# A change to a kernel

A Trainium2 kernel in Tile. Each change is traced through the code before it is run; then its result is given, and at the end why.

## The kernel

This version passes the check below.

~~~python
from collections import deque
from contextlib import ExitStack
import concourse.bass as bass
import concourse.tile as tile
from concourse import bass_isa, mybir
from concourse._compat import with_exitstack
F32 = mybir.dt.float32
I32 = mybir.dt.int32
U8 = mybir.dt.uint8
U16 = mybir.dt.uint16
BF16 = mybir.dt.bfloat16
AF = mybir.ActivationFunctionType
ALU = mybir.AluOpType
AX = mybir.AxisListType
PSUM = bass.MemoryType.PSUM
DRAM = bass.MemoryType.DRAM
P = 128
D = 256
H = 128
LA = 2
CH = 512
ALPHA = 0.01
BETA = 1.0 - ALPHA
LN_EPS = 1e-5
COS_EPS = 1e-4
TINY = 1e-37
MAGIC = 1597463007.0
@with_exitstack
def gnn_stack(ctx: ExitStack, tc: tile.TileContext, a: dict, N: int, out: bass.AP):
    nc = tc.nc
    NT = (N + P - 1) // P
    NP = NT * P
    NB = (NP + CH - 1) // CH
    LASTP = N - (NT - 1) * P
    assert LASTP == P - 1
    def bw(b):
        return min(CH, NP - b * CH)
    def tiles_of(b):
        return range(4 * b, min(4 * b + 4, NT))
    const = ctx.enter_context(tc.tile_pool(name="const", bufs=1))
    big = ctx.enter_context(tc.tile_pool(name="big", bufs=1))
    wts = ctx.enter_context(tc.tile_pool(name="wts", bufs=1))
    cols = ctx.enter_context(tc.tile_pool(name="cols", bufs=2))
    mpool = ctx.enter_context(tc.tile_pool(name="mpool", bufs=2))
    work = ctx.enter_context(tc.tile_pool(name="work", bufs=2))
    dram = ctx.enter_context(tc.tile_pool(name="dram", bufs=1, space=DRAM))
    ps_o = ctx.enter_context(tc.tile_pool(name="ps_o", bufs=5, space=PSUM))
    ps_b = ctx.enter_context(tc.tile_pool(name="ps_b", bufs=3, space=PSUM))
    def bank(name):
        return ps_b.tile([P, CH], F32, tag="pb", name=name)
    engines = mybir.EngineType
    start = tc.manual_schedule(
        engines={engines.PE, engines.Activation, engines.DVE, engines.Pool}
    )
    start.__enter__()
    ones = const.tile([P, P], F32, name="ones")
    nc.vector.memset(ones, 1.0)
    turned = bank("turned")
    for _ in range(8):
        nc.tensor.matmul(turned[:, :P], ones, ones, start=True, stop=True)
    count = const.tile([P, P], F32, name="count")
    nc.vector.memset(count[:, 0:1], 1.0)
    n = 1
    while n < P:
        nc.vector.tensor_scalar(
            count[:, n : 2 * n], count[:, :n], float(n), None, ALU.add
        )
        n *= 2
    part = const.tile([P, P], F32, name="part")
    nc.vector.memset(part, 1.0 / (4 * P))
    for k in range(4):
        nc.tensor.matmul(turned[:, :P], count, part, start=(k == 0), stop=(k == 3))
    ident = const.tile([P, P], F32, name="ident")
    nc.vector.tensor_tensor(ident, turned[:, :P], count, ALU.is_equal)
    V = [
        [big.tile([P, D + 1], F32, name=f"v{i}_{t}") for t in range(NT)]
        for i in range(2)
    ]
    FT = [big.tile([P, 2, CH], F32, name=f"ft{g}") for g in range(NB)]
    mask_d = [dram.tile([P, NT * bw(b)], U8, name=f"mask_d{b}") for b in range(NB)]
    s_d = [dram.tile([1, bw(b)], F32, name=f"s_d{b}") for b in range(NB)]
    a_d = {k: dram.tile([1, 4 * P], F32, name=f"a_d{k}") for k in ("1", "3a", "3b", "3c")}
    t_d = {
        k: [dram.tile([P, 4 * H + 1], F32, name=f"t{k}_d{p}") for p in range(NT // 2)]
        for k in ("0", "2")
    }
    x_d = {
        k: [dram.tile([P, D], F32, name=f"x{k}_d{t}") for t in range(NT)]
        for k in ("2", "3c")
    }
    def load(name, shape, src, pool=wts, tag=None):
        t = pool.tile(shape, F32, tag=tag or name, name=name)
        nc.sync.dma_start(t, src)
        return t
    def load_w(name, pool=wts, tag=None):
        src = a[name].rearrange("(h p) n -> p h n", p=P)
        return load("w_" + name, [P, 2, a[name].shape[1]], src, pool, tag)
    w = {}
    def rsqrt(dst, v, n):
        g = cols.tile([P, n], I32, tag="rs_g", name="rs_g")
        nc.vector.tensor_scalar(g, v.bitcast(I32), -0.5, MAGIC, ALU.mult, ALU.add)
        y = g.bitcast(F32)
        vh = cols.tile([P, n], F32, tag="rs_v", name="rs_v")
        nc.vector.tensor_scalar(vh, v, -0.5, None, ALU.mult)
        for k in range(3):
            q = cols.tile([P, n], F32, tag="rs_q", name="rs_q")
            nc.vector.tensor_tensor(q, y, y, ALU.mult)
            nc.vector.tensor_tensor(q, q, vh, ALU.mult)
            z = dst if k == 2 else cols.tile([P, n], F32, tag="rs_y", name="rs_y")
            nc.vector.scalar_tensor_tensor(z, q, 1.5, y, ALU.add, ALU.mult)
            y = z
    def times(wt, v):
        pr = bank("pr")
        for f in range(2):
            for h in range(2):
                nc.tensor.matmul(
                    pr[:, 2 * f : 2 * f + 2],
                    wt[:, h, f * P : (f + 1) * P],
                    v[:, 2 * h : 2 * h + 2],
                    start=(h == 0),
                    stop=(h == 1),
                )
        return pr[:, :4]
    def gat_rows(key, wt, v):
        c = wts.tile([P, 4], F32, tag="wa", name="wa")
        nc.scalar.copy(
            c.rearrange("p (i f) -> p f i", i=2),
            times(wt, v).rearrange("p (f i) -> p f i", i=2),
        )
        yield
        pr = bank("prt")
        nc.tensor.transpose(pr[:4, :P], c, ident)
        rt = wts.tile([4, P], F32, tag="rt", name="rt")
        nc.scalar.copy(rt, pr[:4, :P])
        nc.sync.dma_start(a_d[key].rearrange("o (c n) -> (o c) n", n=P), rt)
        tag = {"3b": "row_1", "3c": "row_3a"}.get(key, "row_" + key)
        r = wts.tile([P, 2, D], F32, tag=tag, name="row_" + key)
        nc.sync.dma_start(
            r.rearrange("p i n -> p (i n)"),
            a_d[key].rearrange("o n -> (o n)").partition_broadcast(P),
        )
        w["row_" + key] = r
    def load_a(key):
        return load("a_" + key, [P, 4], a["a_" + key])
    def setup1():
        w["1"] = load_w("l1_w")
        wt = load_w("l1_wt", wts, "scratch0")
        v = load_a("1")
        yield
        yield from gat_rows("1", wt, v)
    def setup2():
        wq = load_w("l2_wq", wts, "scratch1")
        wk = load_w("l2_wk", wts, "scratch2")
        bq = load("bq", [P, 2], a["l2_bq"])
        w["v"] = load_w("l2_wvt")
        bv = wts.tile([P, D], F32, tag="bv", name="bv")
        nc.sync.dma_start(bv, a["l2_bv"].partition_broadcast(P))
        w["bv"] = bv
        yield
        pg = bank("pg")
        for f in range(2):
            for h in range(2):
                nc.tensor.matmul(
                    pg[:, f * D : (f + 1) * D],
                    wq[:, h, f * P : (f + 1) * P],
                    wk[:, h, :],
                    start=(h == 0),
                    stop=(h == 1),
                )
        G = wts.tile([P, 2, D], F32, tag="G", name="G")
        nc.scalar.copy(G.rearrange("p s d -> p (s d)"), pg)
        yield
        pu = bank("pu")
        for f in range(2):
            for h in range(2):
                nc.tensor.matmul(
                    pu[:, f : f + 1],
                    wk[:, h, f * P : (f + 1) * P],
                    bq[:, h : h + 1],
                    start=(h == 0),
                    stop=(h == 1),
                )
        u = wts.tile([P, 2], F32, tag="u", name="u")
        nc.scalar.copy(u, pu[:, :2])
        w["G"], w["u"] = G, u
    def setup3a():
        w0t = load_w("l3_w0t", wts, "scratch1")
        w1 = load_w("l3_w1", wts, "scratch2")
        w1t = load_w("l3_w1t", wts, "scratch0")
        v = load_a("3a")
        yield
        pw = bank("pw")
        for f in range(2):
            for h in range(2):
                nc.tensor.matmul(
                    pw[:, f * D : (f + 1) * D],
                    w0t[:, h, f * P : (f + 1) * P],
                    w1[:, h, :],
                    start=(h == 0),
                    stop=(h == 1),
                )
        w01 = wts.tile([P, 2, D], F32, tag="w01", name="w01")
        nc.scalar.copy(w01.rearrange("p s d -> p (s d)"), pw)
        w["3a"] = w01
        yield
        c = wts.tile([P, 4], F32, tag="w1a", name="w1a")
        nc.scalar.copy(c, times(w1t, v))
        yield
        yield from gat_rows("3a", w0t, c)
    def setup3(key, n, tag):
        w[key] = load_w(f"l3_w{n}", wts, tag)
        wt = load_w(f"l3_w{n}t", wts, "scratch1")
        v = load_a(key)
        yield
        yield from gat_rows(key, wt, v)
    def setups():
        for g in (setup1(), setup2(), setup3a()):
            yield from g
            yield
    xTs = {}
    def load_xT(g):
        wd = bw(g)
        xT = work.tile([P, 2, CH], F32, tag="x4k", name="xT", bufs=2)
        src = a["xT"].rearrange("(h p) n -> p h n", p=P)
        if g == 0:
            for q, c in ((nc.scalar, 0), (nc.sync, D)):
                q.dma_start(xT[:, :, c : c + D], src[:, :, c : c + D])
        else:
            nc.sync.dma_start(xT[:, :, :wd], src[:, :, g * CH : g * CH + wd])
        xTs[g] = xT
    def load_x(g):
        for t in tiles_of(g):
            nc.sync.dma_start(V[0][t][:, :D], a["x"][t * P : (t + 1) * P, :])
    def prep0(g):
        wd = bw(g)
        xT = xTs[g]
        ts_ = tiles_of(g)
        ss = cols.tile([P, 2, 4], F32, tag="ss", name="ss")
        if len(ts_) < 4:
            nc.vector.memset(ss, 1.0)
        qks = []
        def squares(k):
            for i in range(2):
                s = qks[k][:, i * H : (i + 1) * H]
                c = ss[:, i, k : k + 1]
                jk = work.tile([P, H], F32, tag=f"sq{i}", name=f"sq{i}", bufs=1)
                if g < 2 and i == 1:
                    nc.vector.tensor_tensor_reduce(
                        jk, s, s, 1.0, 0.0, ALU.mult, ALU.add, c
                    )
                else:
                    nc.scalar.activation(jk, s, AF.Square, accum_out=c)
        for k, t in enumerate(ts_):
            pm = bank("pqk")
            for h in range(2):
                nc.tensor.matmul(
                    pm[:, : 2 * H],
                    xT[:, h, k * P : (k + 1) * P],
                    w["qk"][:, h, :],
                    start=(h == 0),
                    stop=(h == 1),
                )
            tag, bufs = ("y", 6) if g % 2 else ("qk", 4)
            qk = work.tile([P, 2 * H], F32, tag=tag, name="qk", bufs=bufs)
            if g in (1, 2):
                nc.scalar.copy(qk, pm[:, : 2 * H])
            else:
                nc.vector.tensor_copy(qk, pm[:, : 2 * H])
            qks.append(qk)
            if g == 0:
                squares(k)
        yield
        if g > 0:
            for k in range(len(ts_)):
                squares(k)
            yield
        sf = ss.rearrange("p i k -> p (i k)")
        nc.vector.tensor_scalar(sf, sf, COS_EPS * COS_EPS, None, ALU.max)
        rn = cols.tile([P, 8], F32, tag="rn", name="rn")
        rsqrt(rn, sf, 8)
        if g == 1:
            yield
        for k in range(len(ts_)):
            for i in (1, 0):
                s = qks[k][:, i * H : (i + 1) * H]
                c = rn[:, 4 * i + k : 4 * i + k + 1]
                if i == 0:
                    nc.scalar.mul(s, s, c)
                else:
                    nc.vector.tensor_scalar(s, s, c, None, ALU.mult)
        yield
        for i in (1, 0):
            pt = bank("pqkT")
            for k, t in enumerate(ts_):
                s = qks[k][:, i * H : (i + 1) * H]
                nc.tensor.transpose(pt[:, k * P : (k + 1) * P], s, ident)
            if i == 1 and g == 0:
                nc.vector.tensor_copy(FT[g][:, i, :wd], pt[:, :wd])
            else:
                nc.scalar.copy(FT[g][:, i, :wd], pt[:, :wd])
    masks = {}
    def new_mask(b):
        return mpool.tile([P, NT * CH], U8, tag="mask", name="mask")
    def mask(b, j, n=1):
        wd = bw(b)
        return masks[b][:, j * wd : (j + n) * wd]
    def fetch_mask(b):
        m = new_mask(b)
        nc.sync.dma_start(m[:, : NT * bw(b)], mask_d[b])
        return m
    adj_sum = {}
    stages = {}
    adj_order = deque((b, j) for b in range(NB) for j in range(0, NT, 2))
    def load_adj():
        if not adj_order:
            return
        b, j = adj_order.popleft()
        wd = bw(b)
        st = work.tile([P, 2 * CH], I32, tag="stage", name="stage", bufs=3)
        src = a["adj_a"][b] if wd == CH else a["adj_z"]
        nc.sync.dma_start(st[:, : 2 * wd], src[:, j * wd : (j + 2) * wd])
        stages[b, j] = st
    def take_adj(b, j):
        wd = bw(b)
        st = stages.pop((b, j))[:, : 2 * wd]
        if b == 0 and j < 8:
            nc.vector.tensor_scalar(mask(b, j, 2), st, 0, None, ALU.is_gt)
        else:
            t_ = work.tile([P, 2 * CH], BF16, tag="a", name="pos", bufs=3)
            nc.scalar.activation(t_[:, : 2 * wd], st, AF.Relu)
            nc.scalar.activation(mask(b, j, 2), t_[:, : 2 * wd], AF.Sign)
        if j == 0:
            acc = work.tile([P, CH], I32, tag="u", name="acc", bufs=2)
            adj_sum[b] = acc[:, :wd]
            nc.vector.tensor_tensor(adj_sum[b], st[:, :wd], st[:, wd:], ALU.add)
        else:
            acc = adj_sum[b]
            for h in range(2):
                nc.vector.tensor_tensor(
                    acc, acc, st[:, h * wd : (h + 1) * wd], ALU.add
                )
    anyadj = {}
    def sum_adj(b):
        wd = bw(b)
        acc = adj_sum.pop(b)
        af = work.tile([P, CH], F32, tag="e", name="af", bufs=5)
        nc.vector.tensor_copy(af[:, :wd], acc)
        n = len(tiles_of(b))
        pa = bank("pasum")
        for k in range(n):
            nc.tensor.transpose(
                pa[:, k * P : (k + 1) * P], af[:, k * P : (k + 1) * P], ident
            )
        am = cols.tile([P, 4], F32, tag="am0", name="am0")
        nc.vector.tensor_reduce(
            am[:, :n], pa[:, :wd].rearrange("p (k q) -> p k q", q=P), AX.X, ALU.add
        )
        nc.vector.tensor_scalar(am[:, :n], am[:, :n], 0.0, 0.5, ALU.is_gt, ALU.mult)
        anyadj[b] = am
    def masked(b, j, t_):
        wd = bw(b)
        e = work.tile([P, CH], F32, tag="e", name="e", bufs=5)
        nc.vector.scalar_tensor_tensor(
            e[:, :wd], t_[:, :wd], 0.0, mask(b, j), ALU.add, ALU.mult
        )
        return e
    def weights0(b, j):
        wd = bw(b)
        if j % 2 == 0:
            take_adj(b, j)
            load_adj()
        ps = bank("ps")
        nc.tensor.matmul(
            ps[:, :wd],
            FT[j // 4][:, 0, (j % 4) * P : (j % 4 + 1) * P],
            FT[b][:, 1, :wd],
            start=True,
            stop=True,
        )
        t_ = work.tile([P, CH], F32, tag="a", name="ex", bufs=3)
        nc.scalar.activation(t_[:, :wd], ps[:, :wd], AF.Exp)
        return masked(b, j, t_)
    gq = {}
    def block2(b):
        wd = bw(b)
        g = work.tile([P, 2, CH], F32, tag="x4k", name="gT", bufs=2)
        for o in range(2):
            pm = bank("pgq")
            for h in range(2):
                nc.tensor.matmul(
                    pm[:, :wd],
                    w["G"][:, h, o * P : (o + 1) * P],
                    FT[b][:, h, :wd],
                    start=(h == 0),
                    stop=(h == 1),
                )
            nc.scalar.activation(
                g[:, o, :wd], pm[:, :wd], AF.Identity, bias=w["u"][:, o : o + 1]
            )
            yield
        gm = cols.tile([P, 2], F32, tag="gm", name="gm")
        nc.vector.tensor_reduce(
            gm, g[:, :, :wd], AX.X, ALU.max, apply_absolute_value=True
        )
        nc.vector.tensor_tensor(gm, gm, gm, ALU.mult)
        g1 = cols.tile([P, 1], F32, tag="g1", name="g1")
        nc.vector.tensor_tensor(g1, gm[:, 0:1], gm[:, 1:2], ALU.add)
        yield
        pn = bank("pn")
        nc.tensor.matmul(pn[:, :1], ones, g1, start=True, stop=True)
        yield
        n2 = cols.tile([P, 1], F32, tag="n2", name="n2")
        nc.vector.tensor_scalar(n2, pn[:, :1], TINY, None, ALU.max)
        off = cols.tile([P, 1], F32, tag="off", name="off")
        rsqrt(off, n2, 1)
        nc.vector.tensor_tensor(off, off, n2, ALU.mult)
        nc.vector.tensor_scalar(off, off, -1.0, 80.0, ALU.mult, ALU.add)
        nc.vector.tensor_scalar(off, off, 0.0, None, ALU.min)
        gq[b] = g, off
    def weights2(b, j):
        wd = bw(b)
        g, off = gq[b]
        ps = bank("ps")
        for h in range(2):
            nc.tensor.matmul(
                ps[:, :wd],
                FT[j // 4][:, h, (j % 4) * P : (j % 4 + 1) * P],
                g[:, h, :wd],
                start=(h == 0),
                stop=(h == 1),
            )
        t_ = work.tile([P, CH], F32, tag="a", name="ex", bufs=3)
        nc.scalar.activation(
            t_[:, :wd], ps[:, :wd], AF.Exp, bias=off, scale=1.0 / D**0.5
        )
        return masked(b, j, t_)
    class Gat:
        def __init__(self, key):
            self.row = w["row_" + key]
            self.sd = cols.tile([P, 2, NT], F32, tag="sd", name="sd")
            self.th = cols.tile([P, NT], F32, tag="th", name="th")
            self.rh = cols.tile([P, NT], F32, tag="rh", name="rh")
            self.nrh = cols.tile([P, NT], F32, tag="nrh", name="nrh")
            self.u = {}
        def scores(self, t, x):
            for i in range(2):
                jk = work.tile([P, D], F32, tag="ejunk", name="ejunk", bufs=2)
                nc.vector.tensor_tensor_reduce(
                    jk,
                    x,
                    self.row[:, i, :],
                    1.0,
                    0.0,
                    ALU.mult,
                    ALU.add,
                    self.sd[:, i, t : t + 1],
                )
        def shift(self, n):
            mx = cols.tile([P, 2], F32, tag="mx", name="mx")
            nc.vector.tensor_reduce(mx, self.sd[:, :, :n], AX.X, ALU.max)
            am = cols.tile([P, 2], F32, tag="am", name="am")
            nc.gpsimd.partition_all_reduce(am, mx, P, bass_isa.ReduceOp.max)
            self.nd = cols.tile([P, 1], F32, tag="nd", name="nd")
            self.nc = cols.tile([P, 1], F32, tag="ncs", name="ncs")
            self.ub = cols.tile([P, 1], F32, tag="ub", name="ub")
            nc.vector.tensor_scalar(self.nd, am[:, 1:2], -BETA, None, ALU.mult)
            nc.vector.tensor_tensor(self.nc, am[:, 0:1], am[:, 1:2], ALU.add)
            nc.vector.tensor_scalar(
                self.nc, self.nc, -BETA, 60.0, ALU.mult, ALU.add
            )
            nc.vector.tensor_scalar(self.nc, self.nc, 0.0, None, ALU.min)
            nc.vector.tensor_tensor(self.ub, self.nc, self.nd, ALU.subtract)
        def keys(self, lo, hi):
            d = self.sd[:, 1, lo:hi]
            nc.scalar.activation(self.th[:, lo:hi], d, AF.Exp, bias=self.nd)
            nc.scalar.activation(
                self.rh[:, lo:hi], d, AF.Exp, bias=self.nc, scale=ALPHA
            )
            nc.vector.tensor_scalar(
                self.nrh[:, lo:hi], self.rh[:, lo:hi], -1.0, None, ALU.mult
            )
        def rows(self, b):
            n = len(tiles_of(b))
            pr = bank("psr")
            nc.tensor.transpose(pr[:n, :P], self.sd[:, 0, 4 * b : 4 * b + n], ident)
            r = cols.tile([4, P], F32, tag="srow", name="srow")
            nc.scalar.copy(r[:n], pr[:n, :P])
            nc.sync.dma_start(s_d[b].rearrange("o (k p) -> (o k) p", p=P), r[:n])
        def block(self, b):
            wd = bw(b)
            u = work.tile([P, CH], F32, tag="u", name="u", bufs=2)
            nc.sync.dma_start(
                u[:, :wd], s_d[b].rearrange("o n -> (o n)").partition_broadcast(P)
            )
            for _ in range(6):
                yield
            nc.scalar.activation(
                u[:, :wd], u[:, :wd], AF.Exp, bias=self.ub, scale=BETA
            )
            self.u[b] = u
        def weights(self, b, j):
            wd = bw(b)
            t_ = work.tile([P, CH], F32, tag="a", name="re", bufs=3)
            nc.scalar.activation(
                t_[:, :wd],
                self.u[b][:, :wd],
                AF.Relu,
                bias=self.nrh[:, j : j + 1],
                scale=self.th[:, j : j + 1],
            )
            e = work.tile([P, CH], F32, tag="e", name="e", bufs=5)
            nc.vector.scalar_tensor_tensor(
                e[:, :wd],
                t_[:, :wd],
                self.rh[:, j : j + 1],
                mask(b, j),
                ALU.add,
                ALU.mult,
            )
            return e
    def strassen(L, b):
        return L.key == "2" or (L.key == "0" and 0 < b < NB - 1)
    def combine(key, p, v):
        b1, b2 = v[2 * p], v[2 * p + 1]
        b11, b12, b21, b22 = b1[:, H:D], b1[:, :H], b2[:, H:D], b2[:, :H]
        t = work.tile([P, 4 * H + 1], F32, tag="x4k", name="tsum", bufs=2)
        t1, t2, t3, t4 = (t[:, c : c + H] for c in (0, H + 1, 2 * H + 1, 3 * H + 1))
        nc.gpsimd.memset(t[:, H : H + 1], 1.0)
        nc.vector.tensor_tensor(t1, b12, b11, ALU.subtract)
        nc.vector.tensor_tensor(t2, b22, t1, ALU.subtract)
        nc.vector.tensor_tensor(t3, b22, b12, ALU.subtract)
        nc.vector.tensor_tensor(t4, t2, b21, ALU.subtract)
        nc.sync.dma_start(t_d[key][p], t)
    tsums = {}
    def fetch_tsum(key, b, p):
        t = work.tile([P, 4 * H + 1], F32, tag="tsum", name="tsums", bufs=3)
        nc.sync.dma_start(t, t_d[key][p])
        tsums[b, p] = t
    def sums(b, e1, e2):
        hw = bw(b) // 2
        x = work.tile([P, 4, D], F32, tag="acc", name="ssum", bufs=2)
        s1, s2, s3, s4 = (x[:, i, :hw] for i in range(4))
        e11, e21 = e1[:, :hw], e1[:, hw : 2 * hw]
        e12, e22 = e2[:, :hw], e2[:, hw : 2 * hw]
        nc.vector.tensor_tensor(s3, e11, e21, ALU.subtract)
        nc.vector.tensor_tensor(s1, e21, e22, ALU.add)
        nc.vector.tensor_tensor(s2, s1, e11, ALU.subtract)
        nc.vector.tensor_tensor(s4, e12, s2, ALU.subtract)
        return e11, e12, e22, s1, s2, s3, s4
    def places(pos, b):
        o = H + 1
        m = {
            1: ((0, 0, o), (0, o, o)),
            2: ((0, 2 * o, o), (2, 0, o)),
            5: ((2, o, o), (2, 2 * o, o)),
            3: ((3, 0, H), (3, H, H)),
            4: ((3, D, H), (3, D + H, H)),
            6: ((1, 0, H), (1, H, H)),
            7: ((1, D, H), (1, D + H, H)),
        }
        return {
            k: [(g, pos[g][:, c : c + n]) for g, c, n in v[: bw(b) // D]]
            for k, v in m.items()
        }
    def products(pos, b, p, es, v):
        e11, e12, e22, s1, s2, s3, s4 = es
        t = tsums.pop((b, p))
        b1, b2 = v[2 * p], v[2 * p + 1]
        where = places(pos, b)
        todo = []
        x = {1: e11, 2: e12, 3: s4, 4: e22, 5: s1, 6: s2, 7: s3}
        y = {
            1: b1[:, H:],
            2: b2[:, H:],
            3: b2[:, :H],
            4: t[:, 3 * H + 1 :],
            5: t[:, : H + 1],
            6: t[:, H + 1 : 2 * H + 1],
            7: t[:, 2 * H + 1 : 3 * H + 1],
        }
        for k, i in (
            (1, 0), (1, 1), (2, 0), (7, 0), (7, 1), (6, 0), (6, 1),
            (2, 1), (5, 0), (5, 1), (4, 0), (4, 1), (3, 0), (3, 1),
        ):
            if i < len(where[k]):
                g, o = where[k][i]
                todo.append((g, o, x[k][:, i * P : (i + 1) * P], y[k]))
        banks = [t[0] for t in todo]
        for i, (g, o, x, y) in enumerate(todo):
            nc.tensor.matmul(
                o,
                x,
                y,
                start=(p == 0 and g not in banks[:i]),
                stop=(p == NT // 2 - 1 and g not in banks[i + 1 :]),
            )
    def joined(pos, b, c):
        w_ = places(pos, b)
        q = bw(b) // D
        o = H + 1
        def both(k):
            bank_, at, n = {
                1: (0, 0, o), 5: (2, o, o), 3: (3, 0, H), 4: (3, D, H), 6: (1, 0, H), 7: (1, D, H)
            }[k]
            v = pos[bank_][:, at : at + 2 * n].rearrange("p (s n) -> p s n", n=n)
            return v[:, :q, :H]
        c11, c12 = c[:, :q, H:], c[:, :q, :H]
        c21, c22 = c[:, q : 2 * q, H:], c[:, q : 2 * q, :H]
        add, sub = ALU.add, ALU.subtract
        z = cols.tile([P, 4], F32, tag="zc", name="zs")
        nc.scalar.copy(c22, both(1))
        def sums(k):
            v = pos[{1: 0, 5: 2}[k]][:, {1: 0, 5: o}[k] :]
            return v[:, : 2 * o].rearrange("p (s n) -> p s n", n=o)[:, :q, H]
        nc.vector.tensor_copy(z[:, :q], sums(1))
        nc.vector.tensor_copy(z[:, q : 2 * q], sums(5))
        for i in range(q):
            nc.vector.tensor_tensor(
                z[:, i : i + 1], z[:, i : i + 1], w_[2][i][1][:, H:], add
            )
            nc.vector.tensor_tensor(c[:, i, H:], c22[:, i], w_[2][i][1][:, :H], add)
        nc.vector.tensor_tensor(c22, c22, both(6), add)
        nc.vector.tensor_tensor(c21, c22, both(7), add)
        nc.vector.tensor_tensor(c12, c22, both(5), add)
        nc.vector.tensor_tensor(c22, c21, both(5), add)
        nc.vector.tensor_tensor(c21, c21, both(4), sub)
        nc.vector.tensor_tensor(c12, c12, both(3), add)
        return z[:, : 2 * q]
    def turn(x4, n, out, steps=3):
        half = "p k (n t) -> p t k n"
        pl = work.tile([P, 4, 2, D], U16, tag="x4k", name="planes", bufs=2)
        for t in range(2):
            nc.scalar.copy(pl[:, :n, t, :], x4[:, :n, :].bitcast(U16).rearrange(half, t=2)[:, t])
        yield
        tr = work.tile([P, 16, P], U16, tag="stage", name="turned", bufs=3)
        nc.sync.dma_start_transpose(
            out=tr[:, : 4 * n, :], in_=pl[:, :n].rearrange("p k t n -> p (k t n)")
        )
        for _ in range(steps):
            yield
        trv = tr[:, : 4 * n, :].rearrange("p (k t h) i -> p t k h i", t=2, h=2)
        for t in range(2):
            nc.vector.tensor_copy(out(t), trv[:, t])
        yield
    class Sum:
        def __init__(self):
            self.acc = cols.tile([P, D], F32, tag="xsum", name="xsum")
            nc.gpsimd.memset(self.acc, 0.0)
        def add(self, t, x):
            r = LASTP if t == NT - 1 else P
            nc.vector.tensor_tensor(self.acc[:r], self.acc[:r], x[:r], ALU.add)
        def close(self, v):
            pm = bank("pmean")
            nc.tensor.matmul(pm[:, :D], ones, self.acc, start=True, stop=True)
            row = work.tile([P, D], F32, tag="mrow", name="mrow", bufs=1)
            nc.scalar.mul(row, pm[:, :D], 1.0 / N)
            nc.sync.dma_start(v[P - 1 : P, :D], row[P - 1 : P, :])
    def finish(L, b, pos):
        cur, nxt = V[L.i % 2], V[(L.i + 1) % 2]
        ts_ = list(tiles_of(b))
        n = len(ts_)
        wd = bw(b)
        st = cols.tile([P, 4, 2], F32, tag="st", name="st")
        ys = []
        def stats(k):
            bn = cols.tile([P, nc.vector.BN_STATS_DIM], F32, tag="bn", name="bn")
            nc.vector.bn_stats(bn, ys[k])
            nc.vector.bn_aggr(st[:, k, :], bn)
        def follow(ks, vals):
            for k in ks:
                if b == NB - 2:
                    L.late.append((ts_[k], vals[k]))
                else:
                    L.sum.add(ts_[k], vals[k])
                if L.gat_next is not None:
                    L.gat_next.scores(ts_[k], vals[k])
        if L.key == "0":
            am = anyadj.pop(b)[:, :n]
            if strassen(L, b):
                y4 = work.tile([P, 4, D], F32, tag="x4k", name="y4", bufs=2)
                z_ = joined(pos, b, y4)
                nc.vector.tensor_scalar(z_, z_, TINY, None, ALU.max)
            else:
                z_ = cols.tile([P, 4], F32, tag="zc", name="zc")
                for k in range(n):
                    nc.vector.tensor_scalar(
                        z_[:, k : k + 1], pos[k][:, D : D + 1], TINY, None, ALU.max
                    )
            c1 = cols.tile([P, 4], F32, tag="c1", name="c1")
            nc.vector.reciprocal(c1[:, :n], z_[:, :n])
            nc.vector.tensor_tensor(c1[:, :n], c1[:, :n], am, ALU.mult)
            for k in range(n):
                if strassen(L, b):
                    y = y4[:, k, :]
                    nc.scalar.mul(y, y, c1[:, k : k + 1])
                else:
                    y = work.tile([P, D], F32, tag="y", name="y", bufs=6)
                    nc.scalar.mul(y, pos[k][:, :D], c1[:, k : k + 1])
                ys.append(y)
            yield
            z0 = cols.tile([P, 4], F32, tag="z0", name="z0")
            nc.vector.tensor_scalar(z0[:, :n], z_[:, :n], 0.1, None, ALU.is_lt)
            c2 = cols.tile([P, 4], F32, tag="c2", name="c2")
            nc.vector.tensor_scalar(c2[:, :n], am, -1.0, 2.0, ALU.mult, ALU.add)
            for k, t in enumerate(ts_):
                nc.vector.scalar_tensor_tensor(
                    ys[k], cur[t][:, :D], c2[:, k : k + 1], ys[k], ALU.mult, ALU.add
                )
                if k % 2:
                    yield
            pl = bank("plone")
            nc.tensor.transpose(pl[:n, :P], z0[:, :n], ident)
            lone = cols.tile([4, P], U8, tag="lone", name="lone")
            nc.scalar.copy(lone[:n], pl[:n, :P])
            nc.sync.dma_start(mask_d[b], masks[b][:, : NT * wd])
            nc.sync.dma_start(
                mask_d[b][P - 1 : P, (NT - 1) * wd :].rearrange(
                    "o (k p) -> (o k) p", p=P
                ),
                lone[:n],
            )
            for k in range(n):
                stats(k)
                if k % 2:
                    yield
        else:
            p4 = work.tile([P, 4, D], F32, tag="stage", name="p4", bufs=3)
            if L.key == "2":
                z = joined(pos, b, p4)
                nc.vector.tensor_scalar(z, z, TINY, None, ALU.max)
                nc.vector.reciprocal(z, z)
                for k in range(n):
                    nc.scalar.mul(p4[:, k, :], p4[:, k, :], z[:, k : k + 1])
            else:
                for k, t in enumerate(ts_):
                    ri = cols.tile([P, 1], F32, tag="ri", name="ri", bufs=4)
                    nc.vector.tensor_scalar(
                        ri, pos[k][:, D : D + 1], TINY, None, ALU.max
                    )
                    nc.vector.reciprocal(ri, ri)
                    nc.scalar.mul(p4[:, k, :], pos[k][:, :D], ri)
            if L.key in x_d:
                x4 = work.tile([P, 4, D], F32, tag="stage", name="x4", bufs=3)
                xr = [x4[:, k, :] for k in range(4)]
                for k, t in enumerate(ts_):
                    nc.sync.dma_start(xr[k], x_d[L.key][t])
            else:
                xr = [cur[t][:, :D] for t in ts_]
            yield
            es, pTs = {}, {}
            final = L.key == "3c" and b == NB - 1
            if L.key != "2" and not final:
                pT4 = work.tile([P, 4, 2, P], F32, tag="x4k", name="pT4", bufs=2)
                yield from turn(
                    p4,
                    n,
                    lambda t: pT4[:, :n].bitcast(U16).rearrange(
                        "p k h (i t) -> p t k h i", t=2
                    )[:, t],
                    5 if b == NB - 2 else 3,
                )
                pTs = {k: pT4[:, k] for k in range(n)}
            def turned(k):
                pt = bank("ppT")
                for h in range(2):
                    nc.tensor.transpose(
                        pt[:, h * P : (h + 1) * P], p4[:, k, h * P : (h + 1) * P], ident
                    )
                pT = work.tile([P, 2, P], F32, tag="y", name="pT", bufs=6)
                nc.vector.tensor_copy(pT.rearrange("p h n -> p (h n)"), pt[:, :D])
                pTs[k] = pT
            def projected(k):
                if L.key == "2":
                    src = p4[:, k, :]
                else:
                    pm = bank("pproj")
                    pT = pTs.pop(k)
                    for h in range(2):
                        nc.tensor.matmul(
                            pm[:, :D],
                            pT[:, h, :],
                            w[L.w][:, h, :],
                            start=(h == 0),
                            stop=(h == 1),
                        )
                    src = pm[:, :D]
                e = work.tile([P, D], F32, tag="elu_e", name="elu_e", bufs=2)
                if L.key == "2":
                    nc.vector.tensor_scalar(e, src, 0.0, None, ALU.min)
                    nc.scalar.activation(e, e, AF.Exp)
                else:
                    nc.scalar.activation(e, src, AF.Relu, scale=-1.0)
                    nc.scalar.activation(e, e, AF.Exp, scale=-1.0)
                if L.hidden:
                    y = work.tile([P, D], F32, tag="y", name="z", bufs=6)
                    nc.vector.tensor_scalar(y, src, 0.0, None, ALU.max)
                else:
                    y = work.tile([P, D], F32, tag="y", name="y", bufs=6)
                    nc.vector.scalar_tensor_tensor(
                        y, src, 0.0, xr[k], ALU.max, ALU.add
                    )
                es[k] = e
                ys.append(y)
            def activated(k):
                e, y = es.pop(k), ys[k]
                x = nxt[ts_[k]][:, :D] if L.hidden else y
                nc.vector.scalar_tensor_tensor(x, e, -1.0, y, ALU.add, ALU.add)
                if L.hidden:
                    follow([k], {k: x})
                else:
                    stats(k)
            for p in range(n + 2):
                if p >= 2:
                    activated(p - 2)
                    if b == NB - 2:
                        yield
                if 1 <= p <= n:
                    projected(p - 1)
                if p < n and final:
                    turned(p)
                if p > 0 or final:
                    yield
        if not L.hidden:
            v = cols.tile([P, 4], F32, tag="var", name="var")
            nc.vector.tensor_scalar(v[:, :n], st[:, :n, 1], LN_EPS, None, ALU.add)
            r = cols.tile([P, 4], F32, tag="rstd", name="rstd")
            rsqrt(r[:, :n], v[:, :n], n)
            yield
            if L.key in ("1", "3c"):
                o4 = work.tile([P, 4, D], F32, tag="stage", name="o4", bufs=3)
                dsts = [o4[:, k, :] for k in range(n)]
            else:
                dsts = [nxt[t][:, :D] for t in ts_]
            for k, t in enumerate(ts_):
                nc.vector.tensor_scalar(
                    dsts[k],
                    ys[k],
                    st[:, k, 0:1],
                    r[:, k : k + 1],
                    ALU.subtract,
                    ALU.mult,
                )
                if L.key == "3c":
                    q = LASTP if t == NT - 1 else P
                    nc.sync.dma_start(out[t * P : t * P + q, :], dsts[k][:q])
                elif L.key in ("1", "2"):
                    nc.sync.dma_start(x_d["2" if L.key == "1" else "3c"][t], dsts[k])
                if k == 1:
                    yield
            if L.key == "3c":
                return
            yield
            if L.key == "1":
                yield from turn(
                    o4,
                    n,
                    lambda t: FT[b].bitcast(U16).rearrange(
                        "p h (k i t) -> p t k h i", k=4, t=2
                    )[:, t, :n],
                )
                for k, t in enumerate(ts_):
                    pm = bank("pv")
                    for h in range(2):
                        nc.tensor.matmul(
                            pm[:, :D],
                            FT[b][:, h, k * P : (k + 1) * P],
                            w["v"][:, h, :],
                            start=(h == 0),
                            stop=(h == 1),
                        )
                    nc.vector.tensor_tensor(nxt[t][:, :D], pm[:, :D], w["bv"], ALU.add)
                    if k % 2:
                        yield
                        if b < NB - 1:
                            combine("2", t // 2, nxt)
                dsts = [nxt[t][:, :D] for t in ts_]
            for k in range(0, n, 2):
                follow((k, k + 1), dsts)
                yield
        if L.gat_next is not None:
            if b == NB - 2:
                yield
                L.gat_next.shift(ts_[-1] + 1)
                yield
                L.gat_next.keys(0, ts_[-1] + 1)
                yield
            else:
                for _ in range(3):
                    yield
            L.gat_next.rows(b)
        if b == NB - 1:
            for t, x in L.late:
                yield
                L.sum.add(t, x)
            yield
            L.sum.close(nxt[NT - 1])
            if L.key == "1":
                yield
                combine("2", NT // 2 - 1, nxt)
            if L.gat_next is not None:
                L.gat_next.keys(ts_[0], NT)
    class Layer:
        def __init__(self, i, key, gat=False, hidden=False):
            self.i, self.key, self.is_gat, self.hidden = i, key, gat, hidden
            self.w = key
            self.gat = self.gat_next = self.sum = None
            self.late = []
    layers = [
        Layer(0, "0"),
        Layer(1, "1", gat=True),
        Layer(2, "2"),
        Layer(3, "3a", gat=True, hidden=True),
        Layer(4, "3b", gat=True, hidden=True),
        Layer(5, "3c", gat=True),
    ]
    pending = deque()
    def advance():
        while pending:
            try:
                next(pending[0])
                return
            except StopIteration:
                pending.popleft()
    def ahead(L, b):
        if L.is_gat:
            yield from L.gat.block(b)
        elif L.key == "2":
            yield from block2(b)
    steps = [(L, b, j) for L in layers for b in range(NB) for j in range(NT)]
    made = deque()
    def make(s):
        if s >= len(steps):
            return
        L, b, j = steps[s]
        if strassen(L, b) and j % 2 == 0:
            fetch_tsum(L.key, b, j // 2)
        if L.is_gat:
            made.append(L.gat.weights(b, j))
        else:
            made.append((weights0 if L.key == "0" else weights2)(b, j))
            if strassen(L, b) and j % 2:
                e2, e1 = made.pop(), made.pop()
                made.append(None)
                made.append(sums(b, e1, e2))
    for i in range(2):
        for t in range(NT):
            nc.gpsimd.memset(V[i][t][:, D : D + 1], 1.0)
    w["qk"] = load_w("l0_wqk")
    load_xT(0)
    load_xT(1)
    load_adj()
    load_x(0)
    load_adj()
    masks[0] = new_mask(0)
    prep = [prep0(0), prep0(1)]
    next(prep[0])
    next(prep[1])
    next(prep[0])
    next(prep[0], None)
    for s in range(LA):
        make(s)
    prep.pop(0)
    setup = setups()
    pre = iter(())
    for s, (L, b, j) in enumerate(steps):
        last = L.key == "3c"
        first = L.key == "0" and b == 0
        if j == 0:
            wo, no = (CH, 4) if strassen(L, b) else (D + 1, len(tiles_of(b)))
            pos = [ps_o.tile([P, wo], F32, tag="po", name="po") for _ in range(no)]
        if first:
            g, part = (j + 4) // 4, j % 4
            if part == 2 and g + 1 < NB:
                load_x(g + 1)
                if g + 2 < NB:
                    load_xT(g + 2)
                prep.append(prep0(g + 1))
                next(prep[-1])
                if g > 1:
                    next(prep[-1])
                else:
                    next(prep[0])
                    next(prep.pop(0), None)
            if j == 3:
                next(prep[0])
            if g < NB and g > 1 and part < 2:
                next(prep[0], None)
                if part == 1:
                    prep.pop(0)
        if j == 0 and first:
            load_x(1)
            load_xT(2)
            make(s + LA)
            next(prep[0])
        elif j == 1 and first:
            make(s + LA)
            next(prep[0])
        else:
            make(s + LA)
        es = made.popleft()
        if not strassen(L, b):
            for k in range(len(pos)):
                nc.tensor.matmul(
                    pos[k],
                    es[:, k * P : (k + 1) * P],
                    V[L.i % 2][j],
                    start=(j == 0),
                    stop=(j == NT - 1),
                )
        elif j % 2:
            products(pos, b, j // 2, es, V[L.i % 2])
        if s == 3:
            start.__exit__(None, None, None)
        if L.key == "0" and j == NT - 1 - LA:
            sum_adj(b)
        if first and 0 <= j - 9 < NT // 2:
            combine("0", j - 9, V[0])
        advance()
        if L.key == "0" and b < NB - 1:
            if j == 8:
                masks[b + 1] = new_mask(b + 1)
        elif j == 8 and not (last and b == NB - 1):
            nb = (b + 1) % NB
            masks[nb] = fetch_mask(nb)
        if (b, j) == (1, 0):
            if L.key == "1":
                setup = setup3("3b", 2, "w_l0_wqk")
            elif L.key == "3a":
                setup = setup3("3c", 3, "w_l1_w")
        if b >= 1 and j % 3 == 1:
            next(setup, None)
        nl, nb = (L, b + 1)
        if nb == NB:
            nl, nb = (None if last else layers[L.i + 1]), 0
        begin = 14
        if j == 20:
            while pending:
                advance()
        if nl is not None and nl.key != "0":
            if j == begin:
                pre = ahead(nl, nb)
            if j >= begin:
                next(pre, None)
        if j == NT - 1:
            if b == 0 and not last:
                nl = layers[L.i + 1]
                L.sum = Sum()
                if nl.is_gat:
                    if nl.key == "1":
                        while "row_1" not in w:
                            next(setup)
                    nl.gat = Gat(nl.key)
                    L.gat_next = nl.gat
            pending.append(finish(L, b, pos))
            advance()
    while pending:
        advance()
def kernel(**inputs):
    import numpy as np
    import concourse.bacc as bacc
    from concourse.bass_utils import run_bass_kernel_spmd
    g = {k: np.asarray(v) for k, v in inputs.items()}
    N = g["x"].shape[0]
    NT = (N + P - 1) // P
    NP = NT * P
    x = np.zeros((NP, D), np.float32)
    x[:N] = g["x"]
    adj = np.zeros((NP, NP), np.int32)
    adj[:N, :N] = g["adj"].T
    nf = NP // CH
    def blocks(cols, n, wd):
        return cols.reshape(NT, P, n, wd).transpose(2, 1, 0, 3).reshape(n, P, NT * wd)
    def acol(v):
        return np.asarray(v).reshape(2, 2, P).transpose(2, 1, 0).reshape(P, 4)
    arrays = {
        "x": x,
        "xT": x.T,
        "adj_a": blocks(adj[:, : nf * CH], nf, CH),
        "adj_z": blocks(adj[:, nf * CH :], 1, NP - nf * CH)[0],
        "l0_wqk": np.concatenate([g["L0_gnn_Wq"].T, g["L0_gnn_Wk"].T], axis=1),
        "l1_w": g["L1_gnn_W"],
        "l1_wt": g["L1_gnn_W"].T,
        "a_1": acol(g["L1_gnn_a"]),
        "l2_wq": g["L2_gnn_Wq"],
        "l2_wk": g["L2_gnn_Wk"],
        "l2_wvt": g["L2_gnn_Wv"].T,
        "l2_bq": g["L2_gnn_bq"].reshape(2, P).T,
        "l2_bv": g["L2_gnn_bv"],
        "l3_w0t": g["L3_gnn_W0"].T,
        "l3_w1": g["L3_gnn_W1"],
        "l3_w1t": g["L3_gnn_W1"].T,
        "a_3a": acol(g["L3_gnn_a1"]),
        "l3_w2": g["L3_gnn_W2"],
        "l3_w2t": g["L3_gnn_W2"].T,
        "a_3b": acol(g["L3_gnn_a2"]),
        "l3_w3": g["L3_gnn_W3"],
        "l3_w3t": g["L3_gnn_W3"].T,
        "a_3c": acol(g["L3_gnn_a3"]),
    }
    arrays = {"in_" + k: np.ascontiguousarray(v) for k, v in arrays.items()}
    nc = bacc.Bacc("TRN2", target_bir_lowering=False, num_devices=1)
    aps = {
        k[3:]: nc.dram_tensor(
            k, v.shape, mybir.dt.from_np(v.dtype), kind="ExternalInput"
        ).ap()
        for k, v in arrays.items()
    }
    o = nc.dram_tensor("out_x", g["x"].shape, F32, kind="ExternalOutput").ap()
    with tile.TileContext(nc) as tc:
        gnn_stack(tc, aps, N, o)
    r = run_bass_kernel_spmd(nc, [arrays], core_ids=[0])
    return r.results[0]["out_x"]
~~~

## The check

Each version is built for the chip and then run in the instruction-level simulator with its race detector on. The run must end, and the outputs must be finite and agree with the reference within bounds. A version can fail by a data race, a semaphore race, a deadlock, NaN or inf, wrong values, a read of memory that it has not written, or a refusal by the build. The simulator fills memory that was never written with NaN and refuses most reads of bytes that still belong to an earlier tile. Tile gives a tile its slot at its first write; tiles of one tag take their slots in the order in which the code first writes them, while other ready work may be reordered; a deadlock over slots is found when the kernel is built. The race detector takes semaphore waits and drains, with what follows from them, as order. Queue order serves between TensorE's matmuls and transposes, except in the row-tile case below; on another engine it does not order a compute instruction's write after an earlier compute instruction's read, whatever the distance. It also counts as data races, when nothing orders them, two engines on one PSUM bank and 32-partition quadrant, reads included; two matmuls from different row tiles of one tiling mode into one bank and quadrant; and two Pool instructions in which different Q7 cores both read or both write the same 16 partitions, the cores being counted from each operand's start partition. A wait on an engine's compute instruction covers its earlier compute instructions. Most reads of SBUF or PSUM bytes last written under another tensor's name are refused, padding included.

## Change 1, to the kernel above

~~~diff
--- before.py
+++ after.py
@@ -481,11 +481,10 @@
             )
         def rows(self, b):
             n = len(tiles_of(b))
-            pr = bank("psr")
-            nc.tensor.transpose(pr[:n, :P], self.sd[:, 0, 4 * b : 4 * b + n], ident)
-            r = cols.tile([4, P], F32, tag="srow", name="srow")
-            nc.scalar.copy(r[:n], pr[:n, :P])
-            nc.sync.dma_start(s_d[b].rearrange("o (k p) -> (o k) p", p=P), r[:n])
+            nc.sync.dma_start(
+                s_d[b].rearrange("o (k p) -> (o p) k", p=P),
+                self.sd[:, 0, 4 * b : 4 * b + n],
+            )
         def block(self, b):
             wd = bw(b)
             u = work.tile([P, CH], F32, tag="u", name="u", bufs=2)
@@ -626,7 +625,7 @@
         nc.vector.tensor_tensor(c21, c21, both(4), sub)
         nc.vector.tensor_tensor(c12, c12, both(3), add)
         return z[:, : 2 * q]
-    def turn(x4, n, out, steps=3):
+    def turn(x4, n, out, steps=4):
         half = "p k (n t) -> p t k n"
         pl = work.tile([P, 4, 2, D], U16, tag="x4k", name="planes", bufs=2)
         for t in range(2):
@@ -698,8 +697,8 @@
                     nc.scalar.mul(y, pos[k][:, :D], c1[:, k : k + 1])
                 ys.append(y)
             yield
-            z0 = cols.tile([P, 4], F32, tag="z0", name="z0")
-            nc.vector.tensor_scalar(z0[:, :n], z_[:, :n], 0.1, None, ALU.is_lt)
+            lone = cols.tile([P, 4], U8, tag="lone", name="lone")
+            nc.vector.tensor_scalar(lone[:, :n], z_[:, :n], 0.1, None, ALU.is_lt)
             c2 = cols.tile([P, 4], F32, tag="c2", name="c2")
             nc.vector.tensor_scalar(c2[:, :n], am, -1.0, 2.0, ALU.mult, ALU.add)
             for k, t in enumerate(ts_):
@@ -708,16 +707,12 @@
                 )
                 if k % 2:
                     yield
-            pl = bank("plone")
-            nc.tensor.transpose(pl[:n, :P], z0[:, :n], ident)
-            lone = cols.tile([4, P], U8, tag="lone", name="lone")
-            nc.scalar.copy(lone[:n], pl[:n, :P])
             nc.sync.dma_start(mask_d[b], masks[b][:, : NT * wd])
             nc.sync.dma_start(
                 mask_d[b][P - 1 : P, (NT - 1) * wd :].rearrange(
-                    "o (k p) -> (o k) p", p=P
+                    "o (k p) -> (o p) k", p=P
                 ),
-                lone[:n],
+                lone[:, :n],
             )
             for k in range(n):
                 stats(k)
@@ -757,7 +752,7 @@
                     lambda t: pT4[:, :n].bitcast(U16).rearrange(
                         "p k h (i t) -> p t k h i", t=2
                     )[:, t],
-                    5 if b == NB - 2 else 3,
+                    7 if b == NB - 2 else 4,
                 )
                 pTs = {k: pT4[:, k] for k in range(n)}
             def turned(k):
@@ -857,6 +852,7 @@
                     lambda t: FT[b].bitcast(U16).rearrange(
                         "p h (k i t) -> p t k h i", k=4, t=2
                     )[:, t, :n],
+                    6 if b == NB - 2 else 4,
                 )
                 for k, t in enumerate(ts_):
                     pm = bank("pv")
@@ -928,12 +924,17 @@
             yield from block2(b)
     steps = [(L, b, j) for L in layers for b in range(NB) for j in range(NT)]
     made = deque()
+    fetched = set()
     def make(s):
         if s >= len(steps):
             return
         L, b, j = steps[s]
-        if strassen(L, b) and j % 2 == 0:
-            fetch_tsum(L.key, b, j // 2)
+        if j % 2 == 0:
+            for n in (s, s + 2):
+                if n < len(steps) and not (n > s and steps[n] == (layers[2], 0, NT - 2)):
+                    if strassen(*steps[n][:2]) and n not in fetched:
+                        fetch_tsum(steps[n][0].key, steps[n][1], steps[n][2] // 2)
+                        fetched.add(n)
         if L.is_gat:
             made.append(L.gat.weights(b, j))
         else:
~~~

### Trace

1. Hunks in order.
 - `rows`: transpose, PSUM bank `psr`, ScalarE copy and tile `srow` go. One DMA stores `self.sd[:, 0, 4*b:4*b+n]` straight into `s_d[b]`, viewed `(o p) k`.
 - `turn`: default `steps` 3 to 4.
 - `finish`, layer "0": `z0` and the bank `plone` go. `lone` becomes U8 [P, 4], written by VectorE and stored into the last row of `mask_d[b]` through `(o p) k`.
 - The p4 turn gets 7 or 4 steps (was 5 or 3); the o4 turn gets 6 or 4 (was 3).
 - `make`: tag `tsum` (3 buffers) is fetched for `s` and `s + 2`, with the set `fetched` and one exclusion.

2. Sizes. `N` is not printed. `LASTP == P - 1`, a two-tile last block (`bw(b) // D`), and `j == 20` with `combine` at `j - 9` reaching NT//2 fit NT = 26, NB = 7, last block tiles 24 and 25. Those values are used below; the drain at `j == 20` makes the order arguments depend on the last block starting after tile 21.

3. `rows`: are layouts equal? Before, row k of `pr` held column 4b+k of `sd` over p, and landed at k*128+p. Now `(o p) k` sends partition p, element k to k*128+p. For b=0 element [5, 3] goes to 389 both ways. For b=6, n=2, `s_d` has 256 floats and the view is [128, 2]. Shapes match.

4. Are the `sd` bytes written first? `self.sd[:, i, t : t + 1]` is filled by `scores` in `follow` for each tile of the block, before `L.gat_next.rows(b)` in the same generator. For b=5 both come inside the same `finish`. The DMA reads SBUF and writes DRAM, which is legal; a PSUM source would not be, and none remains. `sd` is a Tile tile, so the DVE-to-DMA wait and the slot release are generated. The reader `block(b)` is traced later: `rows(0)` during block 1, `block(0)` at j=14 of block 6. That is closed by the tracked `s_d[b]` dependency.

5. Does the element-strided DMA hang or exceed a limit? The Trainium skill's DMA page says a non-contiguous last dim becomes one descriptor per element, and that the HWDGE limit is 65,535 per engine. Here there are 512 elements; the outer dim 128 spreads over 16 engines, so 32 each plus the semaphore one. It is slow, not illegal. Whether the builder rejects such a pattern is not settled by the printed lines; this stays a residual doubt, shared by the `lone` store.

6. `lone`: `tensor_scalar(lone[:, :n], z_[:, :n], 0.1, None, ALU.is_lt)` is fp32 in, U8 out, in SBUF; `take_adj` already writes U8 by `is_gt` from VectorE. `z_` has columns :n written (`z_[:, k:k+1]` loop, or `joined` returning 2q = n). Destination byte (NT-1)*wd + k*128 + p receives lone[p, k]; before, row k, column p went to the same byte. The DMA reads `lone[:, :n]`, exactly what is written, so no NaN and no foreign bytes.

7. Is the overwrite of row 127 ordered? The whole-mask store comes first in the code, then `lone`, into the same DRAM tile. Queue order on SP gives nothing for these two DMA writes; the write-after-write on `mask_d[b]` is tracked by Tile as a semaphore wait. `fetch_mask` follows by read-after-write. One-byte writes to distinct bytes name each element once.

8. Yield counts, finish(1,5), n=4. The first advance at j=25 reaches yield 1; step j of block 6 reaches yield j+2. p4 turn: yields 2, 3-9, 10. `pT4` is written on the way to yield 10, at j=8. The projection loop yields 11-19, last `pT4` read on the way to 17, at j=15. Yield 22 falls at j=20; the rest is drained there by `while pending: advance()`.
 Tag `x4k` (2 slots): `gT` for layer "2" block 0 arrives at j=14, `planes` was finished at j=1, so the pair is `pT4` and `gT`. The o4 `planes` and the two `tsum` tiles in the drain each need one slot, freed in turn. No third live tile.

9. finish(1,6), n=2, inside layer "2" block 0. Yields: 1; turn 2, 3-6, 7; loop 8-10; 11, 12, 13; turn 14, 15-18, 19; 20; 21; late 22-25; 26; 27. `gT`(0) is live throughout. p4 `planes` at j=0, `pT4` at j=5, last read at j=7, o4 `planes` at j=12, its transpose traced at j=13. `gT`(1) comes at j=14, after that reader. FT[6] is copied at j=17, V tiles 24 and 25 at j=18; their first readers outside this `finish` are `weights2(0, 24)` at step 22 and the product after. All writes precede reads.

10. The last `combine("2", 12)` falls in the drain at j=20 while `gT`(0) and `gT`(1) hold both slots. Does it deadlock? It waits for `gT`(0)'s last reader, the matmul of `weights2(0, 25)` at step 23. That matmul needs FT[6], a bank and earlier weights, none needing t_d p=12. With the old counts (25 yields) it also fell in the same drain, so the change does not move it. The remaining question is whether the prefetch adds an edge.

11. Prefetch. At make(m), traced at step m-2, the set not yet consumed is m-2 (products at step m-1), m and m+2: three tiles, three buffers. The slot taken belonged to m-4, whose products were traced at step m-3. So the wait is on earlier code, no cycle. Key `(b, p)` is reused only between layers "0" and "2", never live together.

12. Is every `t_d` written before its fetch? Layer "0": combine p at j=9+p, last at 21; the first fetch, (1, 0), comes at step 22. Layer "2" block 0: p=0..11 were combined by the drain of finish(1,5). p=12 is excluded at make(22), traced in step 20 before the drain; make(24), in step 22, fetches it as `s`, after the drain. Then (1, 0) is fetched behind it; the live ones are p=11, p=12 and (1, 0), again three. p=11 was fetched at step 18, so products at step 23 do not queue behind p=12 on SP. This closes the question of step 10.

13. GAT layers with 7 steps: `shift` and `keys` of finish(L,5) are traced at latest in the drain at j=20; `block(0)` uses `self.ub` at its seventh next, also j=20, after the drain line. `weights(0, 0)` comes at step 24. Tag `stage` holds at most p4 or turned beside x4 or o4, below 3.

14. Forecast: no fault found. The riskiest new access is the prefetched read of `t_d["2"][12]`, closed by `steps[n] == (layers[2], 0, NT - 2)`; next is the strided DMA's acceptance by the build. A pass is expected.

Verdict before the run: it passes the check (chance of passing: 80 in 100).

### Result

The version passed the check. It also gave the right result on a Trainium2 chip.

## Why change 1 passed

A near version produced NaN or inf:

~~~text
NonfiniteError: t2_d12_213 has 65664 nan elements, 100%
~~~

From that version to this one:

~~~diff
--- before.py
+++ after.py
@@ -925,5 +925,5 @@
     steps = [(L, b, j) for L in layers for b in range(NB) for j in range(NT)]
     made = deque()
-    begun = set()
+    fetched = set()
     def make(s):
         if s >= len(steps):
@@ -931,11 +931,9 @@
         L, b, j = steps[s]
         if j % 2 == 0:
-            if strassen(L, b) and j == 0 and (L.key, b) not in begun:
-                fetch_tsum(L.key, b, 0)
-            if s + 2 < len(steps):
-                L2, b2, j2 = steps[s + 2]
-                if strassen(L2, b2):
-                    fetch_tsum(L2.key, b2, j2 // 2)
-                    begun.add((L2.key, b2))
+            for n in (s, s + 2):
+                if n < len(steps) and not (n > s and steps[n] == (layers[2], 0, NT - 2)):
+                    if strassen(*steps[n][:2]) and n not in fetched:
+                        fetch_tsum(steps[n][0].key, steps[n][1], steps[n][2] // 2)
+                        fetched.add(n)
         if L.is_gat:
             made.append(L.gat.weights(b, j))
~~~

The easiest break is the prefetch of the last pair sum, `t_d["2"][12]`. It is written by `combine("2", NT // 2 - 1, nxt)` at the very end of `finish` for layer "1", last block. With NT = 26 that generator yields 27 times. At step j of layer "2", block 0, `advance()` reaches yield j+2, so step 20 reaches 22 and `while pending: advance()` runs the rest.

In the same step `make(s + LA)` comes earlier. It is make(22), whose `s + 2` is tile 24, the pair p = 12. A fetch there is traced before the write, so no read-after-write edge to that write can exist and the DMA reads unwritten DRAM. The clause `not (n > s and steps[n] == (layers[2], 0, NT - 2))` skips it; make(24), at step 22, then fetches it as `n == s`, after the drain.

The near version tested only `s + 2 < len(steps)` and `strassen(L2, b2)` before its prefetch. Its message names `t2_d12_213`, 65664 elements, which is 128 × 513, the whole [P, 4 * H + 1] tile. The message does not name the reader, but only `fetch_tsum` reads `t_d`, and every read of this tile after the one at make(22) is traced behind the write. The 100% also covers the column that `combine` sets to 1.0, so the tile had not been written. The rule is the check's: never-written memory is NaN. The near version's chip run: not run.

The trace in hindsight. Step 12 decided it: it found make(22) "traced in step 20 before the drain" and the exclusion that moves the fetch to step 22. The recounts agree: 27 yields in step 9, 25 with the old counts in step 10, three live `tsum` tiles in step 11. Step 2 took NT = 26 from indirect evidence, since `N` is not printed; the name `t2_d12` fits it, while the 65664 elements depend on `P` and `H` alone. Step 5's doubt, whether the build accepts the element-strided stores of `sd` and `lone`, is settled by the build and simulator run for acceptance, and by the separate chip run for the right result there.

To carry over. When a fetch through DRAM is moved earlier in a software pipeline, compare for the last item the trace point of the new read with that of its write, since a read traced first gets no dependency on it.
